# A change to a kernel

A Trainium2 kernel in Tile for eight cores. Each change is traced through the code before it is run; then its result is given, and at the end why.

## The inputs

From the reference program:

~~~python
kernel_name = 'mk_vit_tower_d1_tok_img1024_r4_2f1231'
~~~

The reference program's inputs, by name, type and shape, before any split over the cores:

~~~text
x: bfloat16 [16, 3, 96, 96]
L0_tok_W: bfloat16 [256, 768]
L0_tok_b: bfloat16 [256]
L0_tok_cls_token: bfloat16 [1, 1, 256]
L0_tok_pos_embedding: bfloat16 [1, 37, 256]
L0_attn_Wq: bfloat16 [256, 1024]
L0_attn_Wk: bfloat16 [256, 512]
L0_attn_Wv: bfloat16 [256, 512]
L0_attn_Wo: bfloat16 [1024, 256]
L0_ffn_shared_up: bfloat16 [2, 128, 256]
L0_ffn_shared_down: bfloat16 [2, 256, 128]
L0_ffn_routed_up: bfloat16 [16, 128, 256]
L0_ffn_routed_down: bfloat16 [16, 256, 128]
L0_ffn_router_w: bfloat16 [16, 256]
~~~

## The kernel

This version passes the check below.

~~~python
import numpy as np
import ml_dtypes
from concourse import mybir
BF = mybir.dt.bfloat16
F32 = mybir.dt.float32
AF = mybir.ActivationFunctionType
ALU = mybir.AluOpType
AX = mybir.AxisListType
ET = mybir.EngineType
NB, T, D = 2, 37, 128
NT = NB * T
NH, NKV = 8, 4
E = 256
R8 = ("core_a", "core_b", "hbm")
def input_shard_spec():
    return {
        "x": (R8, None, None, None),
        "L0_ffn_routed_up": (R8, None, None),
        "L0_ffn_routed_down": (R8, None, None),
    }
def _constants():
    c = np.zeros((128, 4 * NT), np.float32)
    inv = 1.0 / 10000.0 ** (np.arange(0, D, 2, dtype=np.float32) / D)
    pos = np.tile(np.arange(T, dtype=np.float32), NB)
    ang = np.outer(np.concatenate([inv, inv]), pos)
    quarter = float(D) ** -0.25
    c[:, 0:NT] = np.cos(ang) * quarter
    sign = np.where(np.arange(D) < D // 2, -1.0, 1.0)[:, None]
    c[:, NT:2 * NT] = np.sin(ang) * sign * quarter
    t = np.arange(NT)
    ok = (t[:, None] // T == t[None, :] // T) & (t[None, :] <= t[:, None])
    c[:NT, 2 * NT:3 * NT] = np.where(ok, 0.0, -1e30)
    s = t % T
    sel = np.zeros((128, NT), np.float32)
    sel[s, t] = 1.0
    sel[T, s == 0] = 1.0
    sel[T + 1, s > 0] = 1.0
    c[:, 3 * NT:] = sel
    return c.astype(ml_dtypes.bfloat16)
def kernel(tc, ins, outs):
    nc = tc.nc
    consts = nc.inline_tensor(_constants(), name="vit_consts")
    x = ins["x"]
    out_rows = outs[0][:, :, :].rearrange("(r b) s f -> (b s) r f", r=8)
    with tc.sbuf_pool(name="w", bufs=1) as wp, tc.sbuf_pool(name="a", bufs=1) as ap, \
            tc.psum_pool(name="hp", bufs=1) as hpool, tc.psum_pool(name="sp", bufs=4) as spool, \
            tc.psum_pool(name="ps", bufs=3) as pp:
        nc.scalar.preload_act_table_set("natural_log_exp_and_others")
        Wz = ap.tile([128, 256], BF, name="Wz")
        nc.vector.memset(Wz[:], 0.0)
        R = wp.tile([128, E], BF, name="R")
        nc.vector.memset(R[:], 0.0)
        ident_t = ap.tile([128, 128], BF, name="ident")
        nc.vector.memset(ident_t[:], 1.0)
        nc.gpsimd.affine_select(ident_t[:], ident_t[:], pattern=[[-1, 128]], compare_op=ALU.is_equal, fill=0.0, base=0, channel_multiplier=1)
        nc.gpsimd.dma_start(out=R[T:T + 1, :], in_=ins["L0_tok_cls_token"][0, :, :])
        ident = ident_t[:]
        Xr = ap.tile([128, 2, 6, 8, 16], BF, name="Xr")
        nc.vector.memset(Xr[:], 0.0)
        XT = ap.tile([128, 2, 3, NT], BF, name="XT")
        nc.vector.memset(XT[:], 0.0)
        RW = wp.tile([128, E], BF, name="RW")
        nc.gpsimd.memset(RW[:], 0.0)
        ones = ap.tile([NT, 128], BF, name="ones")
        nc.vector.memset(ones[:], 1.0)
        CJ = ap.tile([128, 3, 128], BF, name="CJ")
        nc.vector.memset(CJ[:], -1.0 / E)
        epsb = ap.tile([NT, 1], F32, name="epsb")
        nc.vector.memset(epsb[:], 1e-5)
        X = wp.tile([36, 1536], BF, name="X")
        nc.sync.dma_start(out=X[:], in_=x[:, :, :, :].rearrange("b c (hp p) w -> (b c hp) (p w)", hp=6))
        W0 = wp.tile([128, 2, 256], BF, name="W0")
        W12 = wp.tile([128, 2, 512], BF, name="W12")
        W = [W0[:], W12[:, :, 0:256], W12[:, :, 256:512]]
        Wd = ins["L0_tok_W"][:, :].rearrange("(a p) d -> p a d", p=128)
        nc.scalar.dma_start(out=W0[:], in_=Wd[:, :, 0:256])
        nc.sync.dma_start(out=W12[:], in_=Wd[:, :, 256:768])
        C = wp.tile([128, 4 * NT], BF, name="C")
        nc.scalar.dma_start(out=C[:], in_=consts[:, :])
        nc.sync.dma_start(out=R[0:T, :], in_=ins["L0_tok_pos_embedding"][0, :, :])
        Wk = wp.tile([128, 2, 512], BF, name="Wk")
        nc.sync.dma_start(out=Wk[:], in_=ins["L0_attn_Wk"][:, :].rearrange("(a p) d -> p a d", p=128))
        nc.sync.dma_start(out=R[T + 1:T + 2, :], in_=ins["L0_tok_b"][:].rearrange("(o e) -> o e", o=1))
        oU = wp.tile([128, 2, 256], BF, name="oU")
        nc.sync.dma_start(out=oU[:], in_=ins["L0_ffn_routed_up"][:, :, :].rearrange("r e h -> e r h"))
        Wq = [wp.tile([128, 2, 512], BF, name=f"Wq{i}") for i in range(2)]
        Wqd = ins["L0_attn_Wq"][:, :].rearrange("(a p) d -> p a d", p=128)
        nc.sync.dma_start(out=Wq[0][:], in_=Wqd[:, :, 0:512])
        nc.sync.dma_start(out=Wq[1][:], in_=Wqd[:, :, 512:1024])
        oD = wp.tile([128, 2, 256], BF, name="oD")
        for r in range(2):
            nc.sync.dma_start(out=oD[:, r:r + 1], in_=ins["L0_ffn_routed_down"][r:r + 1, :, :].rearrange("r (p two) e -> p r (two e)", two=2))
        Wv = wp.tile([128, 2, 512], BF, name="Wv")
        for a in range(2):
            nc.sync.dma_start(out=Wv[:, a], in_=ins["L0_attn_Wv"][128 * a:128 * a + 128, :])
        Wo = wp.tile([128, 8, 256], BF, name="Wo")
        Wod = ins["L0_attn_Wo"][:, :].rearrange("(a p) d -> p a d", p=128)
        for a, b in ((0, 4), (4, 6), (6, 8)):
            nc.sync.dma_start(out=Wo[:, a:b], in_=Wod[:, a:b])
        nc.sync.dma_start(out=RW[0:16, :], in_=ins["L0_ffn_router_w"][:, :])
        sU = wp.tile([128, 2, 256], BF, name="sU")
        for r in range(2):
            nc.sync.dma_start(out=sU[:, r:r + 1], in_=ins["L0_ffn_shared_up"][r:r + 1, :, :].rearrange("r e h -> e r h"))
        sD = wp.tile([128, 2, 256], BF, name="sD")
        for r in range(2):
            nc.sync.dma_start(out=sD[:, r:r + 1], in_=ins["L0_ffn_shared_down"][r:r + 1, :, :].rearrange("r (p two) e -> p r (two e)", two=2))
        mask1 = C[0:NT, 2 * NT:3 * NT]
        mask = mask1.unsqueeze(1).to_broadcast([NT, 4, NT])
        sel = C[:, 3 * NT:4 * NT]
        UT = ap.tile([128, 8, 2, 2, 128], BF, name="UT")
        DT = ap.tile([128, 8, 2, 2, 128], BF, name="DT")
        every = ap.tile([NT, 8, E], BF, name="every")
        cc_scope = tc.collective(replica_groups=[list(range(8))], shared_outs=[UT[:], DT[:], every[:]], sems=4)
        cc = cc_scope.__enter__()
        semU, semD, semG, semG2 = cc.sems
        sched = tc.manual_schedule(engines={ET.PE, ET.DVE, ET.Activation})
        sched.__enter__()
        hT = [hpool.tile([128, NT], F32, name="hT0", tag="h"), None]
        def warm(n, tile):
            flat = tile[:].rearrange("p a b -> p (a b)")[:, 0:256]
            for _ in range(n):
                nc.tensor.matmul(flat, lhsT=Wz[:, 0:128], rhs=Wz[:], start=True, stop=True, skip_group_check=True)
        warm(10, spool.tile([128, 2, 128], F32, name="pz0", tag="s"))
        Xv = X[:].rearrange("q (hf p w c) -> q hf p w c", hf=2, p=8, w=6)
        for hf in range(2):
            nc.vector.tensor_copy(Xr[0:36, hf].rearrange("q w p c -> q p w c"), Xv[:, hf])
        WT = ap.tile([128, 6, 256], BF, name="WT")
        def w_transpose(pw, c, hf):
            for eh in range(2):
                nc.tensor.transpose(pw[:, eh * 128:(eh + 1) * 128], W[c][:, eh, hf * 128:(hf + 1) * 128], ident)
        pX = [pp.tile([128, 3, 2, 6, 6], BF, name="pX", tag="ps") for _ in range(2)]
        def x_transposes(hf):
            for w in range(6):
                nc.tensor.transpose(pX[hf][:, :, :, w, :].rearrange("p c b h -> p b c h"), Xr[:, hf, w].rearrange("q p c -> q (p c)"), ident[:, 0:36])
        def x_evac(hf):
            nc.vector.tensor_copy(
                XT[:, hf].rearrange("p c (b t) -> p (c b) t", b=2)[:, :, 1:T].rearrange("p g (h w) -> p g h w", w=6),
                pX[hf][:].rearrange("p c b w h -> p (c b) h w"))
        def embed(k, first=False, last=False):
            for c in range(2):
                nc.tensor.matmul(hT[c][:], lhsT=WT[:, k, c * 128:(c + 1) * 128], rhs=XT[:, k % 2, k // 2, :], start=first, stop=last, skip_group_check=True)
        x_transposes(0)
        pw0 = pp.tile([128, 2, 256], BF, name="pw0", tag="ps")
        pw1 = spool.tile([128, 2, 256], BF, name="pw1", tag="s")
        pw2 = [spool.tile([128, 256], BF, name="pw2", tag="s") for _ in range(2)]
        for hf in range(2):
            w_transpose(pw0[:, hf], 0, hf)
        x_evac(0)
        nc.scalar.copy(WT[:, 0:2, :], pw0[:])
        x_transposes(1)
        x_evac(1)
        for hf in range(2):
            w_transpose(pw1[:, hf], 1, hf)
        nc.vector.tensor_copy(WT[:, 2:4, :], pw1[:])
        for hf in range(2):
            w_transpose(pw2[hf], 2, hf)
        nc.scalar.copy(WT[:, 4, :], pw2[0][:])
        nc.vector.tensor_copy(WT[:, 5, :], pw2[1][:])
        hT[1] = pp.tile([128, NT], F32, name="hT1", tag="ps")
        embed(0, first=True)
        embed(1)
        embed(2)
        embed(3)
        for c in range(2):
            nc.tensor.matmul(hT[c][:], lhsT=R[:, c * 128:(c + 1) * 128], rhs=sel, start=False, stop=False, skip_group_check=True)
        embed(4)
        embed(5, last=True)
        nc.vector.tensor_scalar_add(CJ[:, 1, :], ident, -1.0 / E)
        def row(dst, src):
            nc.tensor.transpose(dst, src.to_broadcast([NT, 128]), ident[0:NT, 0:NT])
        def centred(pt, h, m):
            for c in range(2):
                nc.tensor.matmul(pt[:, c, :], lhsT=h[:, c * 128:(c + 1) * 128], rhs=ident[0:NT, 0:NT], start=c == 0, stop=False, skip_group_check=True)
            nc.tensor.matmul(pt[:], lhsT=m[:].to_broadcast([NT, 128]), rhs=nident[:].unsqueeze(1).to_broadcast([NT, 2, NT]), start=False, stop=True, skip_group_check=True)
        def t_expert(src, pw=None, rs=(0, 1)):
            if pw is None:
                pw = spool.tile([128, 2, 2, 128], BF, name="pwx", tag="s")
            for r in rs:
                for c in range(2):
                    nc.tensor.transpose(pw[:, r, c, :], src[:, r, c * 128:(c + 1) * 128], ident)
            return pw
        def rot(i, src, engs, t=None):
            if t is None:
                t = ap.tile([128, 2, 4, 2, 64], BF, name=f"rot{i}")
            v = src[:].rearrange("p a (h two d) -> p (a h) two d", two=2, d=64)
            tv = t[:].rearrange("p a h two d -> p (a h) two d")
            for s in range(2):
                if engs[s]:
                    engs[s].tensor_copy(tv[:, :, s, :], v[:, :, 1 - s, :])
            return t
        def mask_rows(S):
            nc.tensor.matmul(S, lhsT=ident[0:NT, 0:NT], rhs=mask, start=True, stop=False, skip_group_check=True)
        def mask_columns(ST):
            nc.tensor.matmul(ST, lhsT=mask1, rhs=ident[0:NT, 0:NT].unsqueeze(1).to_broadcast([NT, 4, NT]), start=True, stop=False, skip_group_check=True)
        UTm = ap.tile([128, 2, 2, 128], BF, name="UTm")
        DTm = ap.tile([128, 2, 2, 128], BF, name="DTm")
        rk = rot(0, Wk, [nc.gpsimd] * 2)
        pwU = t_expert(oU)
        S0 = spool.tile([128, 4, NT], F32, name="S0", tag="s")
        ST0 = spool.tile([128, 4, NT], F32, name="ST0", tag="s")
        S1 = spool.tile([128, 4, NT], F32, name="S1", tag="s")
        mask_rows(S0[0:NT])
        mask_columns(ST0[0:NT])
        hb = ap.tile([128, 2, NT], BF, name="hb")
        nc.vector.tensor_copy(hb[:, 0, :], hT[0][:])
        nc.scalar.copy(hb[:, 1, :], hT[1][:])
        pt1 = [pp.tile([128, NT], F32, name="pt1", tag="ps") for _ in range(2)]
        for k in range(2):
            for c in range(2):
                nc.tensor.matmul(pt1[c][:], lhsT=CJ[:, 1 if k == c else 0, :], rhs=hb[:, k, :], start=k == 0, stop=k == 1)
        pHc = pp.tile([NT, 2, 128], F32, name="pHc", tag="ps")
        for k in range(2):
            nc.tensor.matmul(pHc[:], lhsT=hb[:, k, :], rhs=CJ[:, 1 - k:3 - k, :], start=k == 0, stop=k == 1)
        xT = ap.tile([128, 2, NT], BF, name="xT1")
        nc.vector.tensor_copy(xT[:, 0, :], pt1[0][:])
        nc.scalar.copy(xT[:, 1, :], pt1[1][:])
        mask_rows(S1[0:NT])
        rq = [rot(1, Wq[0], [nc.vector] * 2), None]
        rq[1] = rot(2, Wq[1], [nc.vector, nc.gpsimd])
        nc.vector.tensor_copy(UTm[:], pwU[:])
        nident = ap.tile([NT, NT], BF, name="nident")
        nc.vector.tensor_scalar_mul(nident[:], ident[0:NT, 0:NT], -1.0 / E)
        sq = ap.tile([NT, E], BF, name="sq")
        ss = ap.tile([NT, 1], F32, name="ss")
        nc.scalar.activation(sq[:], pHc[:].rearrange("t a p -> t (a p)"), AF.Square, accum_out=ss[:])
        lv1 = ap.tile([NT, 1], F32, name="lv1")
        nc.scalar.activation(lv1[:], ss[:], AF.Ln, bias=epsb[:], scale=1.0 / E)
        rs1 = ap.tile([NT, 1], F32, name="rs1")
        rb1 = ap.tile([NT, 1], BF, name="rb1")
        nc.scalar.activation(rb1[:], lv1[:], AF.Exp, scale=-0.5)
        prs = hpool.tile([128, NT], BF, name="prs", tag="h")
        csr = ap.tile([128, 2, NT], BF, name="csr")
        cs = csr[:].unsqueeze(2).to_broadcast([128, 2, 3, NT])
        def rope_tables():
            row(prs[:], rb1[:])
            nc.vector.tensor_tensor(csr[:], C[:, 0:2 * NT].rearrange("p (k t) -> p k t", k=2), prs[:].unsqueeze(1).to_broadcast([128, 2, NT]), op=ALU.mult)
        cc.remote_dma_broadcast_einops(UT[:].rearrange("p R a b c -> p R (a b c)"), UTm[:].rearrange("p a b c -> p (a b c)"), remote_sem=semU, repeat="R p f -> S p R f")
        ORDER = [(0, 1, 4), (5, 6, 7), (2, 3, 8), (9, 10, 11)]
        def head_w(hh):
            if hh < 4:
                return Wk[:].rearrange("p a (h d) -> p a h d", h=4)[:, :, hh], rk[:, :, hh].rearrange("p a two d -> p a (two d)")
            q, j = divmod(hh - 4, 4)
            return Wq[q][:].rearrange("p a (h d) -> p a h d", h=4)[:, :, j], rq[q][:, :, j].rearrange("p a two d -> p a (two d)")
        def qk(g, between=None):
            ps = pp.tile([128, 2, 3, NT], F32, name="pqk", tag="ps")
            for j, hh in enumerate(ORDER[g]):
                if between and j == 1:
                    between()
                for r, wt in enumerate(head_w(hh)):
                    for c in range(2):
                        nc.tensor.matmul(ps[:, r, j, :], lhsT=wt[:, c, :], rhs=xT[:, c, :], start=c == 0, stop=c == 1)
            return ps
        def rope(g, ps, lo=0, hi=3, ab=None):
            if ab is None:
                ab = ap.tile([128, 2, 3, NT], BF, name=f"ab{g}")
            nc.vector.tensor_tensor(ab[:, :, lo:hi, :], ps[:, :, lo:hi, :], cs[:, :, lo:hi, :], op=ALU.mult)
            return ab
        def drain(g, ps):
            raw = ap.tile([128, 2, 3, NT], BF, name=f"raw{g}")
            nc.scalar.copy(raw[:], ps[:])
            return raw
        def kadd(g, ab, eng):
            K = ap.tile([128, 2, NT], BF, name=f"K{g}")
            eng.tensor_tensor(K[:], ab[:, 0, 0:2], ab[:, 1, 0:2], op=ALU.add)
            return K
        def scores(S, abk, abq, K):
            for j in range(4):
                a = abk[:, :, 2] if j == 0 else abq[:, :, j - 1]
                for r in range(2):
                    nc.tensor.matmul(S[0:NT, j, :], lhsT=a[:, r], rhs=K[:, j // 2, :], start=False, stop=r == 1, skip_group_check=True)
        def scores_t(ST, abk, abq, K):
            for j in range(4):
                a = abk[:, :, 2] if j == 0 else abq[:, :, j - 1]
                for r in range(2):
                    nc.tensor.matmul(ST[0:NT, j, :], lhsT=K[:, j // 2, :], rhs=a[:, r], start=False, stop=False, skip_group_check=True)
        def softmax_max(g, S):
            nmx = ap.tile([NT, 4], BF, name=f"nmx{g}")
            nc.vector.tensor_reduce(nmx[:], S[0:NT], axis=AX.X, op=ALU.max, negate=True)
            return nmx
        def subtract_max(ST, nmx):
            for j in range(4):
                nc.tensor.matmul(ST[0:NT, j, :], lhsT=nmx[:, j:j + 1].to_broadcast([NT, NT]), rhs=ident[0:NT, 0:NT], start=False, stop=True, skip_group_check=True)
        def softmax_exp(g, ST):
            PT = ap.tile([NT, 4, NT], BF, name=f"PT{g}")
            nc.scalar.activation(PT[:], ST[0:NT], AF.Exp)
            return PT
        def sums(g, PT):
            for j in range(4):
                nc.tensor.matmul(pS[g][:, j:j + 1], lhsT=PT[:, j, :], rhs=ones[:, 0:1], start=True, stop=True, skip_group_check=True)
        def inverse(g):
            ri = ap.tile([NT, 4], BF, name=f"ri{g}")
            with nc.allow_low_precision("softmax weights are rounded to bf16"):
                nc.vector.reciprocal(ri[:], pS[g][:])
            return ri
        OT = ap.tile([128, NH, NT], BF, name="OT")
        def attend(g, PT):
            pO = pp.tile([128, 4, NT], F32, name="pO", tag="ps")
            for j in range(2):
                kv = g * 2 + j
                nc.tensor.matmul(pO[:, 2 * j:2 * j + 2, :], lhsT=V[:, kv * 128:(kv + 1) * 128], rhs=PT[:, 2 * j:2 * j + 2, :], start=True, stop=True)
            return pO
        def attended(g, pO):
            O = ap.tile([128, 4, NT], BF, name=f"O{g}")
            nc.scalar.copy(O[:], pO[:])
            return O
        def spread(g, ri):
            pR = pp.tile([128, 4, NT], BF, name="pR", tag="ps")
            for j in range(4):
                nc.tensor.transpose(pR[:, j, :], ri[:, j:j + 1].to_broadcast([NT, 128]), ident[0:NT, 0:NT])
            return pR
        def normalize(g, pO, pR):
            nc.vector.tensor_tensor(OT[:, 4 * g:4 * g + 4, :], pR[:], pO[:], op=ALU.mult)
        def project(g):
            for h in range(4 * g, 4 * g + 4):
                nc.tensor.matmul(H[:], lhsT=OT[:, h, :], rhs=Wo[:, h, :], start=False, stop=h == NH - 1, skip_group_check=True)
        pv = None
        def v_half(c):
            nc.tensor.matmul(pv[:], lhsT=xT[:, c, :], rhs=Wv[:, c, :], start=c == 0, stop=c == 1)
        pA = qk(0)
        rawA = drain(0, pA)
        pB = qk(1)
        rawB = drain(1, pB)
        rope_tables()
        pC = qk(2)
        abA = rope(0, rawA)
        KA = kadd(0, abA, nc.gpsimd)
        abB = rope(1, rawB)
        rawC = drain(2, pC)
        abC = rope(2, rawC, 0, 2)
        KC = kadd(1, abC, nc.gpsimd)
        rope(2, rawC, 2, 3, abC)
        pD = qk(3)
        rawD = drain(3, pD)
        abD = rope(3, rawD)
        nc.scalar.activation(rs1[:], lv1[:], AF.Exp, scale=-0.5)
        pv = pp.tile([NT, 512], F32, name="pv", tag="ps")
        v_half(0)
        v_half(1)
        V = ap.tile([NT, 512], BF, name="V")
        nc.scalar.mul(V[:], pv[:], rs1[:])
        ST1 = spool.tile([128, 4, NT], F32, name="ST1", tag="s")
        mask_columns(ST1[0:NT])
        H = hpool.tile([NT, E], F32, name="H", tag="h")
        for c in range(2):
            nc.tensor.matmul(H[:, c * 128:(c + 1) * 128], lhsT=hb[:, c, :], rhs=ident, start=c == 0, stop=False, skip_group_check=True)
        scores(S0, abA, abB, KA)
        nm0 = softmax_max(0, S0)
        scores_t(ST0, abA, abB, KA)
        scores(S1, abC, abD, KC)
        nm1 = softmax_max(1, S1)
        subtract_max(ST0, nm0)
        PT0 = softmax_exp(0, ST0)
        scores_t(ST1, abC, abD, KC)
        subtract_max(ST1, nm1)
        PT1 = softmax_exp(1, ST1)
        pS = [spool.tile([NT, 4], F32, name="pS", tag="s") for _ in range(2)]
        sums(0, PT0)
        ri0 = inverse(0)
        pO0 = attend(0, PT0)
        O0 = attended(0, pO0)
        pwD = t_expert(oD, None, (0,))
        sums(1, PT1)
        pR0 = spread(0, ri0)
        ri1 = inverse(1)
        normalize(0, O0, pR0)
        pO1 = attend(1, PT1)
        O1 = attended(1, pO1)
        t_expert(oD, pwD, (1,))
        pR1 = spread(1, ri1)
        normalize(1, O1, pR1)
        nc.scalar.copy(DTm[:], pwD[:])
        cc.remote_dma_broadcast_einops(DT[:].rearrange("p R a b c -> p R (a b c)"), DTm[:].rearrange("p a b c -> p (a b c)"), remote_sem=semD, repeat="R p f -> S p R f")
        project(0)
        project(1)
        sUT = ap.tile([128, 2, 2, 128], BF, name="sUT")
        sDT = ap.tile([128, 2, 2, 128], BF, name="sDT")
        RT = ap.tile([128, 2, 16], BF, name="RT")
        pr = spool.tile([128, 2, 16], BF, name="pr", tag="s")
        for c in range(2):
            nc.tensor.transpose(pr[:, c, :], RW[:, c * 128:(c + 1) * 128], ident[:, 0:16])
        nc.scalar.mul(RT[:], pr[:], 0.5)
        st2 = ap.tile([NT, 6], F32, name="st2")
        nc.vector.bn_stats(st2[:], H[:])
        hb2 = ap.tile([NT, E], BF, name="hb2")
        nc.scalar.copy(hb2[:], H[:])
        mv2 = ap.tile([NT, 2], F32, name="mv2")
        nc.vector.bn_aggr(mv2[:], st2[:])
        hm2 = ap.tile([NT, 1], BF, name="hm2")
        nc.vector.tensor_scalar_mul(hm2[:], mv2[:, 0:1], float(E))
        lv2 = ap.tile([NT, 1], F32, name="lv2")
        nc.scalar.activation(lv2[:], mv2[:, 1:2], AF.Ln, bias=epsb[:])
        rb2 = ap.tile([NT, 1], BF, name="rb2")
        nc.scalar.activation(rb2[:], lv2[:], AF.Exp, scale=-0.5)
        nc.scalar.preload_act_table(AF.Gelu)
        pwS = t_expert(sU)
        pwS2 = t_expert(sD)
        nc.vector.tensor_copy(sUT[:], pwS[:])
        pt2 = pp.tile([128, 2, NT], F32, name="pt2", tag="ps")
        centred(pt2, hb2, hm2)
        xc2 = ap.tile([128, 2, NT], BF, name="xc2")
        nc.vector.tensor_copy(xc2[:], pt2[:])
        prs2 = spool.tile([128, NT], BF, name="prs2", tag="s")
        row(prs2[:], rb2[:])
        x2 = ap.tile([128, 2, NT], BF, name="x2")
        nc.vector.tensor_tensor(x2[:], xc2[:], prs2[:].unsqueeze(1).to_broadcast([128, 2, NT]), op=ALU.mult)
        nc.vector.tensor_copy(sDT[:], pwS2[:])
        cc.wait_inc(semU, 16, acquire=[UT[:]])
        cc.wait_inc(semD, 16, acquire=[DT[:]])
        pl = spool.tile([NT, 16], F32, name="pl", tag="s")
        for c in range(2):
            nc.tensor.matmul(pl[:], lhsT=x2[:, c, :], rhs=RT[:, c, :], start=c == 0, stop=c == 1)
        SLOTS = [(16, 17, 0, 1, 2, 3), (4, 5, 6, 7, 8, 9), (10, 11, 12, 13, 14, 15)]
        def up_w(e):
            return sUT[:, e - 16] if e >= 16 else UT[:, e // 2, e % 2]
        def down_w(e):
            return sDT[:, e - 16] if e >= 16 else DT[:, e // 2, e % 2]
        pu = []
        def up(g):
            p = pp.tile([128, 6, NT], F32, name="pu", tag="ps")
            for j, e in enumerate(SLOTS[g]):
                for c in range(2):
                    nc.tensor.matmul(p[:, j, :], lhsT=up_w(e)[:, c, :], rhs=x2[:, c, :], start=c == 0, stop=c == 1)
            pu.append(p)
        m8 = ap.tile([NT, 8], F32, name="m8")
        nc.vector.max(m8[:], pl[:])
        th = ap.tile([NT, 16], F32, name="th")
        nc.scalar.activation(th[:], pl[:], AF.Tanh, bias=m8[:, 0:1], scale=-1.0)
        up(0)
        up(1)
        up(2)
        act = [ap.tile([128, 6, NT], BF, name=f"act{g}") for g in range(3)]
        for g in range(3):
            nc.scalar.activation(act[g][:], pu[g][:], AF.Gelu)
        om = ap.tile([NT, 16], F32, name="om")
        nc.vector.tensor_scalar_add(om[:], th[:], 1.0)
        top = ap.tile([NT, 16], F32, name="top")
        nc.vector.tensor_scalar(top[:], pl[:], m8[:, 3:4], None, op0=ALU.is_ge)
        rb = ap.tile([NT, 16], F32, name="rb")
        nc.vector.reciprocal(rb[:], om[:])
        g1 = ap.tile([NT, 17], BF, name="g1")
        nc.vector.scalar_tensor_tensor(g1[:, 0:16], rb[:], -0.5, top[:], op0=ALU.add, op1=ALU.mult)
        sr = ap.tile([NT, 1], F32, name="sr")
        nc.vector.reduce_sum(sr[:], rb[:], axis=AX.X)
        seen = ap.tile([128, 1], BF, name="seen")
        nc.vector.tensor_copy(seen[:], act[0][:, 0, 0:1])
        se = ap.tile([NT, 1], F32, name="se")
        nc.vector.tensor_scalar_add(se[:], sr[:], -8.0)
        rse = ap.tile([NT, 1], F32, name="rse")
        nc.vector.reciprocal(rse[:], se[:])
        pY = pp.tile([128, 2, NT], F32, name="pY", tag="ps")
        pg = [spool.tile([128, 4, NT], BF, name="pga", tag="s"), spool.tile([128, 6, NT], BF, name="pgb", tag="s"), pp.tile([128, 6, NT], BF, name="pgc", tag="ps")]
        pgr = spool.tile([128, NT], BF, name="pgr", tag="s")
        def gate(k):
            src = g1[:, k:k + 1] if k < 11 else g2[:, k - 11:k - 10]
            dst = pg[0][:, k] if k < 4 else pg[1][:, k - 4] if k < 10 else pg[2][:, k - 10] if k < 16 else pgr[:]
            nc.tensor.transpose(dst, src.to_broadcast([NT, 128]), ident[0:NT, 0:NT])
        Hp = H[:].rearrange("t (p two) -> t two p", two=2)
        ag = [ap.tile([128, 6, NT], BF, name=f"ag{g}") for g in range(3)]
        def gate_mul(g, lo, hi):
            nc.vector.tensor_tensor(ag[g][:, lo:hi], pg[g][:, lo - 2:hi - 2] if g == 0 else pg[g][:, lo:hi], act[g][:, lo:hi], op=ALU.mult)
        def expert(g, j):
            return (act if SLOTS[g][j] >= 16 else ag)[g][:, j, :]
        def down_t(g, lo, hi):
            for j in range(lo, hi):
                e = SLOTS[g][j]
                for c in range(2):
                    nc.tensor.matmul(pY[:, c, :], lhsT=down_w(e)[:, c, :], rhs=expert(g, j), start=e == 0 and c == 0, stop=e == 10, skip_group_check=True)
        def down(g, lo, hi):
            for j in range(lo, hi):
                nc.tensor.matmul(Hp, lhsT=expert(g, j), rhs=down_w(SLOTS[g][j]), start=False, stop=False, skip_group_check=True)
        for k in range(4):
            gate(k)
        down(0, 0, 1)
        gate_mul(0, 2, 6)
        for k in range(4, 10):
            gate(k)
        g2 = ap.tile([NT, 6], BF, name="g2")
        nc.scalar.copy(g2[:, 5:6], rse[:])
        nc.vector.tensor_scalar_mul(g2[:, 0:5], g1[:, 11:16], rse[:])
        gate_mul(1, 0, 6)
        down(0, 1, 2)
        gate(10)
        down_t(0, 2, 4)
        for k in range(11, 17):
            gate(k)
        down_t(0, 4, 6)
        gate_mul(2, 0, 2)
        gate_mul(2, 2, 6)
        rows = ap.tile([128, NT], BF, name="rows")
        nc.scalar.copy(rows[:], pgr[:])
        down_t(1, 0, 6)
        down_t(2, 0, 1)
        YT = ap.tile([128, 2, NT], BF, name="YT")
        nc.vector.tensor_tensor(YT[:], pY[:], rows[:].unsqueeze(1).to_broadcast([128, 2, NT]), op=ALU.mult)
        down(2, 1, 6)
        for c in range(2):
            nc.tensor.matmul(Hp[:, c, :], lhsT=YT[:, c, :], rhs=ident, start=False, stop=c == 1, skip_group_check=True)
        mine = ap.tile([NT, E], BF, name="mine")
        nc.scalar.copy(mine[:], H[:])
        sched.__exit__(None, None, None)
        PARTS = ((slice(0, T), semG), (slice(T, NT), semG2))
        for rows, sem in PARTS:
            cc.remote_dma_broadcast_einops(every[rows], mine[rows], remote_sem=sem, repeat="R p f -> S p R f")
        for rows, sem in PARTS:
            cc.wait_inc(sem, 16, acquire=[every[rows]])
        cc_scope.__exit__(None, None, None)
        for rows, sem in PARTS:
            nc.sync.dma_start(out=out_rows[rows], in_=every[rows])
~~~

## The check

Each version is built for the chip and then run in the instruction-level simulator with its race detector on. The run must end, and the outputs must be finite and agree with the reference within bounds. A version can fail by a data race, a semaphore race, a deadlock, NaN or inf, wrong values, a read of memory that it has not written, or a refusal by the build. The simulator fills memory that was never written with NaN and refuses most reads of bytes that still belong to an earlier tile. Tile gives a tile its slot at its first write; tiles of one tag take their slots in the order in which the code first writes them, while other ready work may be reordered; a deadlock over slots is found when the kernel is built. The race detector takes semaphore waits and drains, with what follows from them, as order. Queue order serves between TensorE's matmuls and transposes, except in the row-tile case below; on another engine it does not order a compute instruction's write after an earlier compute instruction's read, whatever the distance. It also counts as data races, when nothing orders them, two engines on one PSUM bank and 32-partition quadrant, reads included; two matmuls from different row tiles of one tiling mode into one bank and quadrant; and two Pool instructions in which different Q7 cores both read or both write the same 16 partitions, the cores being counted from each operand's start partition. A wait on an engine's compute instruction covers its earlier compute instructions. Most reads of SBUF or PSUM bytes last written under another tensor's name are refused, padding included.

## Change 1, to the kernel above

~~~diff
--- before.py
+++ after.py
@@ -390,7 +390,7 @@
         lv2 = ap.tile([NT, 1], F32, name="lv2")
         nc.scalar.activation(lv2[:], mv2[:, 1:2], AF.Ln, bias=epsb[:])
         rb2 = ap.tile([NT, 1], BF, name="rb2")
-        nc.scalar.activation(rb2[:], lv2[:], AF.Exp, scale=-0.5)
+        nc.gpsimd.tensor_scalar(rb2[:], mv2[:, 1:2], 1e-5, -0.5, op0=ALU.add, op1=ALU.pow)
         nc.scalar.preload_act_table(AF.Gelu)
         pwS = t_expert(sU)
         pwS2 = t_expert(sD)
~~~

### Trace

1. The diff has one hunk. `nc.scalar.activation(rb2[:], lv2[:], AF.Exp, scale=-0.5)` becomes `nc.gpsimd.tensor_scalar(rb2[:], mv2[:, 1:2], 1e-5, -0.5, op0=ALU.add, op1=ALU.pow)`. The writer of `rb2` moves from ScalarE to Pool, and the source moves from `lv2` to `mv2[:, 1:2]`. `rb2` stays `[74, 1]` BF. No pool tag, PSUM tile, collective semaphore or shape changes. `lv2` stays written and loses its only reader.

2. Operands. `mv2` is `ap.tile([NT, 2], F32, name="mv2")` and `rb2` is `ap.tile([NT, 1], BF, name="rb2")`; the pool `ap` is an SBUF pool. The Trainium skill's PSUM page bars Pool from PSUM; neither operand is there. `mv2[:, 1:2]` starts 4 bytes into its row, a multiple of the fp32 size. The output is 2-byte aligned. The two scalars are immediates, so the shared-dtype rule for pointer scalars does not arise.

3. Is the source written before the read? `nc.vector.bn_aggr(mv2[:], st2[:])` writes both columns, and column 1 is the variance that the Ln line also reads as `mv2[:, 1:2]`. The producer is on DVE and the reader on Pool. Tile tracks the read after write and emits the semaphore. The tile has one name, one slot and no later writer, so no write after read remains open.

4. Values. Before: exp(-0.5 · ln(var + 1e-5)), with `epsb` set by `nc.vector.memset(epsb[:], 1e-5)`. After: (var + 1e-5)^(-0.5). The operand order of the pow is base first, scalar second, as with `op0=ALU.add`, since no reverse flag is given. For var = 1 both give about 0.999995. For var = 0 the base is 1e-5 and the result about 316, finite. Variance is not negative, so the base stays positive. Both results are rounded to BF; the difference is at most a rounding step. The scale enters `x2`, whose scores choose the top four by `is_ge` against `m8[:, 3:4]`. A changed scale multiplies a token's whole row alike, so the ranking barely moves.

5. Does the build object to a BF result of `pow`? The kernel wraps only `nc.vector.reciprocal(ri[:], pS[g][:])` in `allow_low_precision`. The new instruction is elementwise, without a reduction or accumulator output; `scalar_tensor_tensor(g1[:, 0:16], ...)` writes BF unwrapped. The Trainium skill does not say whether Pool takes `pow`. Nothing printed excludes it, so this remains as residual risk.

6. Consumer. `row(prs2[:], rb2[:])` reads `rb2` as the transpose input `src.to_broadcast([NT, 128])`. The PE therefore waits on Pool in place of ScalarE. `prs2`, tag "s", keeps its order among `pwS`, `pwS2` and `pl`, because no first write in PSUM has moved. Slot rotation over the four "s" slots is unchanged.

7. Could the PE stall behind Pool for ever? The manual schedule covers `{ET.PE, ET.DVE, ET.Activation}`, so Pool is ordered by Tile. Pool's printed work before this is `affine_select`, the `R` load, a memset, the `rot` copies and two `kadd` calls, none of which needs `rb2`. Which engine carries the broadcasts and `cc.wait_inc(semU, 16, ...)` is not printed. If Pool carries them, the waits need other cores' `UTm` and `DTm`. `DTm` is written by `nc.scalar.copy(DTm[:], pwD[:])`, ahead of `H`'s statistics on every core, and needs no `rb2`. So even waits placed ahead of the new instruction can be met, and no cycle forms.

8. Pool neighbours. Core k works on partitions 16k to 16k+15. Input and output both start at partition 0, over 74 partitions, so each core reads and writes its own rows. Earlier Pool writes are to other tiles: `rk`, `rq`, `K0`, `K1`, `RW`. No Pool instruction reads what another core wrote here.

9. ScalarE neighbours. The Ln line still stands before `nc.scalar.preload_act_table(AF.Gelu)`; the removed Exp was the last user of the old set there. Later calls are Tanh and Gelu, as before. The unread `lv2` costs an instruction and harms nothing: it is written once, under its own name. The earlier `lv1` path and its two Exp calls are untouched.

10. Weighing. The riskiest new access is Pool's read of `mv2` and the PE's read of `rb2` after it; both close through Tile's tracking of `bn_aggr(mv2[:], st2[:])` and `row(prs2[:], rb2[:])`. The formula is the same inverse square root. The only open point is the acceptance of `pow` on Pool. The forecast is that the version passes.

Verdict before the run: it passes the check (chance of passing: 86 in 100).

### Result

The version was refused by the build.

~~~text
AssertionError: tensor_scalar on nc.gpsimd: op0=add and op1=pow must each be one of bypass, add, subtract, mult, max, min, is_equal, is_gt, is_ge, is_le, is_lt, the Pool engine's TENSOR_SCALAR op set (neuron-cc: NCC_IXCG966 "Instruction engine check failed (Pool)"; a bit-vector op pair is a Vector-engine-only form there, NCC_IBIR766). not_equal and the bit-vector ops run on nc.vector.tensor_scalar; divide, pow, mod and abs_max on neither engine's tensor_scalar
~~~

## Trying a fix

The build refuses the one changed line, `nc.gpsimd.tensor_scalar(rb2[:], mv2[:, 1:2], 1e-5, -0.5, op0=ALU.add, op1=ALU.pow)`. Its `add` belongs to the Pool set that the message lists; its `pow` does not, and the message denies `pow` to `nc.vector.tensor_scalar` as well, so another engine would not cure it. Steps 5 and 10 left this point open. A repair can form (var + 1e-5)^(-0.5) from listed operations. Newton's step y·(1.5 - 0.5·v·y·y) needs only `mult` and `add`, so the work stays on Pool. The seed 2/(1 + v), from one DVE reciprocal, never exceeds v^(-0.5), so the iteration converges from below. No other printed `pow` remains.

~~~diff
--- before.py
+++ after.py
@@ -391,5 +391,20 @@
         nc.scalar.activation(lv2[:], mv2[:, 1:2], AF.Ln, bias=epsb[:])
         rb2 = ap.tile([NT, 1], BF, name="rb2")
-        nc.gpsimd.tensor_scalar(rb2[:], mv2[:, 1:2], 1e-5, -0.5, op0=ALU.add, op1=ALU.pow)
+        ve2 = ap.tile([NT, 1], F32, name="ve2")
+        nc.gpsimd.tensor_scalar(ve2[:], mv2[:, 1:2], 1e-5, None, op0=ALU.add)
+        half2 = ap.tile([NT, 1], F32, name="half2")
+        nc.gpsimd.tensor_scalar(half2[:], ve2[:], 1.0, 0.5, op0=ALU.add, op1=ALU.mult)
+        ny2 = ap.tile([NT, 1], F32, name="ny2")
+        nc.vector.reciprocal(ny2[:], half2[:])
+        for it in range(16):
+            nsq = ap.tile([NT, 1], F32, name=f"nsq{it}")
+            nc.gpsimd.tensor_tensor(nsq[:], ny2[:], ny2[:], op=ALU.mult)
+            nvs = ap.tile([NT, 1], F32, name=f"nvs{it}")
+            nc.gpsimd.tensor_tensor(nvs[:], nsq[:], ve2[:], op=ALU.mult)
+            nfa = ap.tile([NT, 1], F32, name=f"nfa{it}")
+            nc.gpsimd.tensor_scalar(nfa[:], nvs[:], -0.5, 1.5, op0=ALU.mult, op1=ALU.add)
+            nxt = rb2 if it == 15 else ap.tile([NT, 1], F32, name=f"nxt{it}")
+            nc.gpsimd.tensor_tensor(nxt[:], ny2[:], nfa[:], op=ALU.mult)
+            ny2 = nxt
         nc.scalar.preload_act_table(AF.Gelu)
         pwS = t_expert(sU)
~~~

Every Pool operation is now `add` or `mult` on SBUF tiles from partition 0, each result in its own tile. Small values grow by about 1.5 a step, so 16 steps cover v from 1e-5 to about 1e5, finer than bf16 rounding. The new DVE reciprocal waits only for Pool work that needs `mv2`, so no cycle forms. Sixty-three small tiles of 74 partitions are added. What remains is SBUF room and Pool's acceptance of these forms. Chance of passing: 85 in 100.

The patched version passed the check.

The pass confirms that Pool's `tensor_scalar` accepts the patched `add` and `mult` forms; it was not run on a chip. The patch cures the refusal and keeps the work on Pool, apart from the one reciprocal on DVE. "Sixty-three small tiles" should be 66: three before the loop, 48 in it and 15 `nxt` tiles. It gives up one instruction for a chain through DVE, and accuracy for variances far above 1e5.

## Why change 1 failed

The deciding rule comes from the build's assertion: each op of a Pool `tensor_scalar` must belong to that engine's op set, whatever the output's dtype. Before the change, ScalarE's Ln and Exp formed the inverse square root, so no `tensor_scalar` had to raise a power. Memory, alignment and order play no part, and the replaced formula was a sound inverse square root.

On a chip. The build refuses this version, so no program exists and nothing reaches a chip.

The trace in hindsight. Step 5 went wrong. It asked "Does the build object to a BF result of `pow`?", which concerns the output's dtype and not the op, and then let "Nothing printed excludes it" leave the matter as residual risk under a forecast of a pass. Step 2 checked memory, alignment and the scalars, but never the op pair.

The printed code gave signs, not the op list. Each inverse square root that the kernel computes is a ScalarE Ln followed by Exp with `scale=-0.5`, and `ALU.pow` appears nowhere in it. Someone who knows the builder's op set could name the fault from the one line.

Step 4 stated the operand order of `pow` as fact; no run shows it. The patched version avoids the question, since it uses no `pow`.

Step 7 supposed that Pool might carry `cc.wait_inc(semU, 16, ...)`. By default that call executes nothing and holds no engine; this core's later accesses to the acquired buffer wait for the count. Its conclusion that no cycle forms stands. Step 8's list of earlier Pool writes leaves out `ident_t`, which `affine_select` writes; nothing turns on it.

To carry over. When a change moves arithmetic into a Pool `tensor_scalar`, check each of `op0` and `op1` against that engine's op set before tracing values or order; `pow` is accepted by neither Pool's nor VectorE's `tensor_scalar`.
